# A change to a kernel

A Trainium2 kernel in raw Bass. Each change is traced through the code before it is run; then its result is given, and at the end why.

## The inputs

The reference program's inputs, by name, type and shape:

~~~text
x: float32 [2, 256, 256]
ctx_1024: float32 [2, 4096, 256]
mask_1x1xSxS2_bk1: bool [1, 1, 256, 4096]
L0_xattn_w_q: float32 [256, 256]
L0_xattn_b_q: float32 [256]
L0_xattn_w_k: float32 [256, 256]
L0_xattn_b_k: float32 [256]
L0_xattn_w_v: float32 [256, 256]
L0_xattn_b_v: float32 [256]
L0_xattn_w_o: float32 [256, 256]
L0_xattn_b_o: float32 [256]
L0_attn_Wq: float32 [256, 256]
L0_attn_Wk: float32 [256, 256]
L0_attn_Wv: float32 [512, 256]
L0_attn_Wg: float32 [512, 256]
L0_attn_Wo: float32 [256, 512]
L0_attn_gnorm_w: float32 [128]
L0_ffn_gate_w: float32 [256, 8]
L0_ffn_gate_b: float32 [8]
L0_ffn_expert_w: float32 [8, 256, 256]
L0_ffn_expert_b: float32 [8, 256]
~~~

## The kernel

This version passes the check below. Parts that the changes do not touch are left out, as marked.

~~~python
from contextlib import ExitStack, contextmanager
import numpy as np
import concourse.bass as bass
from concourse import mybir
F32 = mybir.dt.float32
BF16 = mybir.dt.bfloat16
I32 = mybir.dt.int32
U8 = mybir.dt.uint8
U16 = mybir.dt.uint16
ALU = mybir.AluOpType
ACT = mybir.ActivationFunctionType
AXX = mybir.AxisListType.X
AXXY = mybir.AxisListType.XY
P = 128
NB = 2
NQ = 256
D = 256
NKEY = 4096
NBLK = NKEY // P
NH, DK = 16, 16
QT = NQ // P
TT = NB * QT
KIN = D // P
KB = 7
CH = KB * P
HC = CH // 2
G = 4
# ... lines 28 to 30 left out
PADV = 32
# ... lines 32 to 36 left out
K_PART = (0, 1, 2, 0, 1, 0)
Q_PART = (0, 0, 0, 1, 1, 2)
NPROD = len(K_PART)
MROW = NPROD * DK
KROWS = MROW + 3
HF = P // DK
HIDDEN = -1e30
# ... lines 44 to 47 left out
NE = 8
# ... lines 49 to 51 left out
TILES = QT * G
NT = STAGES * TILES
# ... lines 54 to 63 stand in the diff
        st, i = divmod(m, TILES)
        if m < FIRST_TILES:
            out.append(-1)
        elif st == 1:
            out.append((m - FIRST_TILES) // 2)
# ... lines 69 to 72 left out
TILES_AT = {n: [m for m in range(NT) if TILE_STEP[m] == n] for n in range(-1, NU)}
# ... lines 74 to 82 left out
A0, QB, S0, OB, XB = 0, 2, 4, 6, 7
# ... lines 84 to 91 left out
PER = {"k_ready": 8, "k_hi": 4, "k_rest": 4, "k_taken": 4, "k_mid": 4, "k_cut": 4, "v_ready": NVP + 2, "v_evac": NVP + 2,
       "max_ready": NT, "max_read": NT, "diff_ready": STAGES,
       "max_cut": STAGES, "alpha_ready": STAGES, "rows_turned": STAGES, "mrows_ready": STAGES, "score_ready": 2 * NU,
       "prob_ready": 2 * NU, "prob_used": NU, "outT_ready": STAGES, "out_turned": STAGES, "scaled": STAGES,
       "combined": STAGES, "hide_ready": 1, "pad_taken": 1, "masks_loaded": 32, "ctx_loaded0": 16, "ctx_loaded1": 16,
       "mrows_loaded0": 8 * STAGES, "mrows_loaded1": 8 * STAGES,
# ... lines 98 to 107 left out
AT_BANKS = (0, 1, 5, 6)
# ... lines 109 to 112 left out
PAIR_BANKS = (5, 6, 1, 7)
RET_BANKS = (1, 7, 3, 4)
class Chunk:
    def __init__(self, sems, it, loop):
        self.sems, self.it, self.loop = sems, it, loop
        self.ring = GENERAL_RING if loop else RING
        self.ring_at = {what: n for n, what in enumerate(self.ring)}
    def __getitem__(self, name):
# ... lines 121 to 126 stand in the diff
        return S0 if n in (1, 2) and not self.loop else self.pair("k", n)
    def value_bank(self, n):
        return (S0 if self.loop else OB) + n % 2
def build(nc, a):
    with ExitStack() as ctx:
        def sb(name, shape, dt=F32):
            return ctx.enter_context(nc.sbuf_tensor(name, shape, dt))
        def sem(name):
            return ctx.enter_context(nc.semaphore(name))
        ident = sb("ident", [P, P])
# ... lines 137 to 139 left out
        x_in = sb("x_in", [P, TT, D])
        xbo = sb("xbo", [P, TT, D])
        xn = sb("xn", [P, TT, D])
        xnT = sb("xnT", [P, KIN, TT * P])
        wq = sb("wq", [P, KIN, D])
        wk = sb("wk", [P, KIN, D])
# ... lines 146 to 148 left out
        bq4 = sb("bq4", [P, KIN])
        bk = sb("bk", [P, KIN])
# ... lines 151 to 177 left out
        mask_all = sb("mask_all", [P, QT, NKEY], U8)
# ... lines 179 to 181 left out
        ctxT = sb("ctxT", [P, NB, KIN, CH])
# ... lines 183 to 186 left out
        k_full = sb("k_full", [P, 2, CH])
        kpart = sb("kpart", [P, KIN, 3, CH], BF16)
        kstack = sb("kstack", [P, NB, NH, CH], BF16)
        qstack = sb("qstack", [P, NH, NB, NQ], BF16)
        vals = sb("vals", [P, NB, KB, VROW])
        prob = sb("prob", [P, PROBS, 2 * NQ])
# ... lines 193 to 200 left out
        mrows = sb("mrows", [3 * G, 2, NQ], BF16)
        acc = sb("acc", [P, STAGES, TILES, E1])
        rsum = sb("rsum", [P, STAGES, TILES])
        stats = sb("stats", [P, TT, 6])
# ... lines 205 to 212 left out
        nw = sb("nw", [P, 4, QT * RH])
        sumsq = sb("sumsq", [P, TT, RH])
# ... lines 215 to 221 stand in the diff
        sums = w_late[:, 0:half].bitcast(U16)
        sums2 = w_late[:, half:half + half // 2].bitcast(U16)
# ... lines 224 to 245 left out
        squares = late1[:, 5120:6144].rearrange("p (t c) -> p t c", t=2)
        at_tok = late2[:, 0:TT * D].rearrange("p (t c) -> p t c", t=TT)
# ... lines 248 to 263 stand in the diff
            eng.sem_inc(s["settled"], 1)
        @contextmanager
        def each_window(eng, count):
            with eng.Fori(0, NCH) as it:
                with eng.If(it < count):
                    yield Chunk(loop_sems, it, True)
        def loops_done(eng, count):
            eng.wait_ge(s["windows_added"], count + 1)
        def is_fast(eng):
            eng.wait_ge(s["fast_ready"], 1)
# ... lines 274 to 280 stand in the diff
                             ).then_inc(loaded, 16)
# ... lines 282 to 312 stand in the diff
                sp.dma_start(qstack[MROW:KROWS, G * g:G * g + G, b, :], mrows[:, st % 2, :]).then_inc(c[f"mrows_loaded{st % 2}"], 16)
            def late_weights():
                sp.dma_start(w_ret[:, :, :], a["w_ret"].rearrange("(c p) n -> p c n", p=P)).then_inc(s["late_loaded"], 16)
                sp.dma_start(w_reto[:, :, :], a["w_reto"].rearrange("(c p) n -> p c n", p=P)).then_inc(s["late_loaded"], 16)
            def late_constants():
                sp.dma_start(bo_row[:, :], a["bo"].rearrange("(a n) -> a n", a=1).to_broadcast([P, D])).then_inc(s["w_loaded"], 16)
                sp.dma_start(wo[:, :, :], a["wo"].rearrange("(c p) n -> p c n", p=P)).then_inc(s["wo_loaded"], 16)
# ... lines 320 to 325 left out
                sp.dma_start(gb_row[:, :], a["gb"].rearrange("(a n) -> a n", a=1).to_broadcast([P, NE])).then_inc(s["late_loaded"], 16)
            def late_experts():
                sp.dma_start(w_exp[0], a["w_exp"][:, 0:P, :].rearrange("e p n -> p e n")).then_inc(s["late_loaded"], 16)
                sp.dma_start(w_exp[1], a["w_exp"][:, P:2 * P, :].rearrange("e p n -> p e n")).then_inc(s["late_loaded"], 16)
            def write_out():
                for t in range(TT):
                    sp.wait_ge(s["pair_read"], NE * (t + 1))
# ... lines 333 to 346 stand in the diff
                load_rows(only, 1)
                stack_keys(only, 2)
                load_rows(only, 2)
                stack_keys(only, 3)
# ... lines 351 to 357 stand in the diff
                late_experts()
                for st in range(5, STAGES):
                    load_rows(only, st)
                write_out()
            with sp.If(fast < 1):
                sp.dma_start(index[:, :], a["index"]).then_inc(s["index_loaded"], 16)
                sp.wait_ge(s["more_ready"], 2)
# ... lines 365 to 388 left out
        def _(pool):
            for where in (onesb[:, :], ones[:, :], vals[:, :, :, :]):
                pool.memset(where, 1.0).then_inc(s["const_ready"], 1)
            pool.memset(signs[:, 0:1], 1.0)
            pool.memset(signs[:, 1:2], -1.0)
# ... lines 394 to 414 stand in the diff
                    pool.wait_ge(*c.at(f"k_stacked{n - 2}", 96))
# ... lines 416 to 433 stand in the diff
                settle(pool)
                pool.wait_ge(*c.at("masks_loaded", 32))
                settle(pool)
                for kt in range(KB):
                    keys = slice(kt * P, (kt + 1) * P)
                    if kt < W0_OWN:
                        pool.tensor_scalar(hide_q[:, :, keys], mask_q[:, :, keys], HIDDEN, None, ALU.mult)
                        ins = pool.tensor_scalar(hide_k[:, kt, :], mask_k[:, kt, :], HIDDEN, None, ALU.mult)
                    else:
                        pool.tensor_scalar(hide_q[:, :, keys], mask_q[:, :, keys], pad[:, 0:1], HIDDEN, ALU.add, ALU.mult)
                        ins = pool.tensor_scalar(hide_k[:, kt, :], mask_k[:, kt, :], pad[:, 0:1], HIDDEN, ALU.add, ALU.mult)
                ins.then_inc(c["hide_ready"], 1)
# ... lines 446 to 453 stand in the diff
                keys_cut(only, 2)
                keys_cut(only, 3)
                stream_and_bias()
            with pool.If(fast < 1):
                pool.wait_ge(s["more_ready"], 2)
                count = pool.value_load(n_windows[0:1, 0:1], min_val=1, max_val=NCH)
                pool.wait_ge(s["pad_copied"], 1)
# ... lines 461 to 472 left out
        def _(pe):
            def warm_up(count, where):
                for _ in range(count):
# ... lines 476 to 498 stand in the diff
            def take_pair(c, kind, n):
                at = c.ring_at[kind, n]
                if at >= 2:
                    if c.loop:
# ... lines 503 to 528 stand in the diff
                        mm = pe.matmul(out[:, (k - blocks[0]) * D:(k - blocks[0] + 1) * D], ctxT[:, b, i, k * P:(k + 1) * P], wv[:, i, :],
                                       start=(i == 0), stop=(i == KIN - 1))
                mm.then_inc(c["v_ready"], 1)
            def values(c, n):
                if n == 0:
                    pe.wait_ge(s["wv_loaded"], 16)
                if n >= 2:
                    pe.wait_ge(*c.at("v_evac", n - 1))
                value_blocks(c, 0, range(2 * n, min(2 * n + 2, KB)), bank[:, c.value_bank(n), :])
# ... lines 538 to 540 left out
            def max_tile(c, m):
                st, i = divmod(m, TILES)
# ... lines 543 to 555 stand in the diff
                        pe.wait_ge(s["hide_first"], 2)
                pair = take_pair(c, "m", m)
                h = G * g + j
                for half_ in range(2):
                    out = bank[:, pair + half_, 0:HC]
                    hides = c.loop or half_ == 0
                    mm = pe.matmul(out, qstack[0:MROW, h, b, qt * P:(qt + 1) * P], kstack[0:MROW, b, h, half_ * HC:(half_ + 1) * HC],
                                   start=True, stop=not hides, skip_group_check=True)
                    if c.loop:
                        mm = pe.matmul(out, identb[:, :], hide_q[:, qt, half_ * HC:(half_ + 1) * HC], start=False, stop=True, skip_group_check=True)
                    elif half_ == 0:
                        pe.matmul(out[:, 0:P], identb[:, :], hide_q0[:, qt, :], start=False, stop=True, skip_group_check=True)
                mm.then_inc(c["max_ready"], 1)
# ... lines 569 to 575 left out
            def turn_rows(c, st):
                pe.wait_ge(*c.at("max_cut", st + 1))
                take_last_bank(c, "rows", st)
                for qt in range(QT):
                    mm = pe.transpose(xbank_b[0:3 * G, qt * P:(qt + 1) * P],
                                      mpart[:, st % 2, qt, :, :].rearrange("p c h -> p (c h)"), identb[:, :])
                mm.then_inc(c["rows_turned"], 1)
            def turn_outputs(c, st):
                pe.wait_ge(*c.at("outT_ready", st + 1))
                take_last_bank(c, "out", st)
                for qt in range(QT):
                    mm = pe.transpose(bank[:, XB, qt * P:(qt + 1) * P], outT[:, st % 2, qt * P:(qt + 1) * P], ident[:, :])
                mm.then_inc(c["out_turned"], 1)
            def scores(c, u, jj):
                st, kt = divmod(u, KB)
                b, g = divmod(st, NG)
                n = 2 * u + jj
                if n >= 2:
# ... lines 594 to 601 stand in the diff
                    h = G * g + 2 * jj + hh
                    mm = pe.matmul(out[:, hh * NQ:(hh + 1) * NQ], kstack[0:KROWS, b, h, kt * P:(kt + 1) * P], qstack[0:KROWS, h, b, :],
                                   start=(hh == 0 or not hides), stop=not hides, skip_group_check=True)
                if hides:
                    hidden = hide_k[:, kt, :] if c.loop else hide_k0[:, :]
                    mm = pe.matmul(out, identb[:, :], hidden.unsqueeze(1).to_broadcast([P, 2, NQ]),
                                   start=False, stop=True, skip_group_check=True)
                mm.then_inc(c["score_ready"], 1)
            def weighted(c, u):
# ... lines 611 to 615 left out
                for j in range(G):
                    e = (G * g + j) * E1
                    mm = pe.matmul(bank[32 * j:32 * j + PADV, OB, 0:NQ], vals[:, b, kt, e:e + PADV],
# ... lines 619 to 621 left out
            def steps(c):
                pe.wait_ge(s["ones_loaded"], 16)
                for n in range(NU):
                    st, kt = divmod(n, KB)
                    tiles = list(TILES_AT[n])
# ... lines 627 to 686 left out
            def tail_of_all():
# ... lines 688 to 825 left out
                pair(3, 0)
# ... lines 827 to 839 stand in the diff
                for i in range(2 * LATE // ODD_LATE):
                    pe.matmul(bank[0:1, OB, 0:ODD_LATE], signs[:, 0:1], shown[:, i * ODD_LATE:(i + 1) * ODD_LATE],
                              start=(i == 0), stop=(i == 2 * LATE // ODD_LATE - 1), skip_group_check=True)
            def odd_early():
                pe.wait_ge(s["odd_ready"], 2)
                for i in range(EARLY // 2 // ODD_EARLY):
                    pe.matmul(bank[0:1, OB, ODD_LATE:ODD_ALL], signs[:, 1:2], hidden_early[:, i * ODD_EARLY:(i + 1) * ODD_EARLY],
                              start=(i == 0), stop=(i == EARLY // 2 // ODD_EARLY - 1), skip_group_check=True)
# ... lines 848 to 866 stand in the diff
                tail_of_all()
            turns.clear()
            sides.clear()
            with pe.If(fast < 1):
                pe.wait_ge(s["seen_ready"], 1)
                pe.matmul(bank[0:1, XB, 0:NBLK], ones[:, 0:1], flags[:, :], start=True, stop=True).then_inc(s["seen_summed"], 1)
                pe.wait_ge(s["pad_ready"], 1)
# ... lines 874 to 897 left out
        def _(act):
# ... lines 899 to 901 left out
            act.dma_start(mask_q0[:, :, :], a["mask"][:, FIRST * P:(FIRST + 1) * P].rearrange("(t p) k -> p t k", p=P)).then_inc(s["first_masks"], 16)
            act.dma_start(mask_k0[:, :], a["maskT"][FIRST * P:(FIRST + 1) * P, :]).then_inc(s["first_masks"], 16)
            act.wait_ge(s["ident_ready"], 16)
            act.copy(identb[:, :], ident[:, :]).then_inc(s["ident_ready"], 1)
            act.wait_ge(s["bias_loaded"], 32)
            act.mul(bq4[:, :], bq[:, :], DK ** -0.5).then_inc(s["bias_ready"], 1)
            act.wait_ge(s["bias_ready"], 1)
# ... lines 909 to 939 stand in the diff
                    b, blocks, src = 0, range(2 * n, min(2 * n + 2, KB)), bank[:, c.value_bank(n), :]
                else:
                    pair = c.pair("v", n - NVP)
                    b, blocks, src = 1, range(4 * (n - NVP), min(4 * (n - NVP) + 4, KB)), bank[:, pair:pair + 2, :].rearrange("p b k -> p (b k)")
                nk = len(blocks)
                act.copy(vals[:, b, blocks[0]:blocks[0] + nk, 0:NH * E1].rearrange("p k (h e) -> p k h e", e=E1)[:, :, :, 0:DK],
                         src[:, 0:nk * D].rearrange("p (k h d) -> p k h d", k=nk, h=NH)).then_inc(c["v_evac"], 1)
            def rows_out(c, st):
                act.wait_ge(*c.at("rows_turned", st + 1))
                if st >= 2:
                    if c.loop:
                        settle(act)
                    act.wait_ge(*c.at(f"mrows_loaded{st % 2}", 16 * (st // 2)))
                act.copy(mrows[:, st % 2, :], xbank_b[0:3 * G, 0:NQ]).then_inc(c["mrows_ready"], 1)
# ... lines 954 to 959 left out
            def outputs_out(c, st):
# ... lines 961 to 965 left out
                act.copy(outT[:, st % 2, :], bank[:, OB, 0:NQ]).then_inc(c["outT_ready"], 1)
            def exps(c, n):
                u, jj = divmod(n, 2)
                act.wait_ge(*c.at("score_ready", n + 1))
                if jj == 0 and u >= 3:
                    if c.loop:
# ... lines 972 to 978 stand in the diff
                    exps(c, 2 * n)
                    exps(c, 2 * n + 1)
                    if n in LATER and not c.loop:
                        kind, i = LATER[n]
                        (keys_out if kind == "k" else values_out)(c, i if kind == "k" else NVP + i)
# ... lines 984 to 1065 left out
                take_weights(2)
                take_weights(3)
# ... lines 1068 to 1098 stand in the diff
                tail_of_all()
            takes.clear()
            with act.If(fast < 1):
                act.wait_ge(s["pad_spread"], 1)
                act.copy(pads[:, :], bank[:, OB, 0:NCH]).then_inc(s["pad_copied"], 1)
                act.wait_ge(s["more_ready"], 2)
# ... lines 1105 to 1121 left out
        def _(dve):
# ... lines 1123 to 1128 left out
            def pre(ins, wait=True):
                then("dve_pre", ins, wait)
# ... lines 1131 to 1142 left out
            def normalize(which, src, tiles, done, between=(), scale=1.0):
                t0, m = tiles[0], len(tiles)
                for t in tiles:
                    then(which, dve.bn_aggr(moments[:, t, :], stats[:, t, :]), t == tiles[-1])
                if scale == 1.0:
                    then(which, dve.tensor_scalar(nw[:, 0, 0:m], moments[:, t0:t0 + m, 1], EPS, None, ALU.add))
                else:
                    then(which, dve.tensor_scalar(nw[:, 0, 0:m], moments[:, t0:t0 + m, 1], scale ** -2, EPS * scale ** -2, ALU.mult, ALU.add))
                rsqrt(which, nw[:, 0, 0:m], nw[:, 1, 0:m], nw[:, 2, 0:m], nw[:, 3, 0:m], between)
                for t in tiles:
                    dve.tensor_scalar(xn[:, t, :], src[:, t, :], moments[:, t, 0:1], nw[:, 3, t - t0:t - t0 + 1],
                                      ALU.subtract, ALU.mult).then_inc(s[done], 1)
            def layernorms(which, src, tiles, done, between=()):
                for t in tiles:
# ... lines 1157 to 1202 stand in the diff
                pre(dve.memset(mrun[:, :, :], FLOOR_NEG), False)
                pre(dve.memset(wnd[:, :, :], 1.0))
# ... lines 1205 to 1212 left out
                dve.tensor_scalar(flags[:, :], blocks[:, :], ALL_HIDDEN - 0.5, None, ALU.is_lt).then_inc(s["seen_ready"], 1)
# ... lines 1214 to 1225 left out
                dve.tensor_scalar(n_windows[:, :], wnd[:, 11, 0:1], 1.0, None, ALU.max).then_inc(s["more_ready"], 1)
# ... lines 1227 to 1232 left out
                dve.tensor_scalar(chunk_list[:, :], first_of[:, :], 1.0, 0.0, ALU.subtract, ALU.max).then_inc(s["more_ready"], 1)
# ... lines 1234 to 1267 left out
            def combine(c, st):
                src = bank[:, XB, 0:NQ].rearrange("p (i e) -> p i e", e=PADV)[:, :, 0:E1]
                if c.loop:
                    dve.wait_ge(*c.at("scaled", st + 1))
                    settle(dve)
                    dve.wait_ge(*c.at("out_turned", st + 1))
# ... lines 1274 to 1280 stand in the diff
                for n in range(NU):
                    for m in TILES_AT[n]:
# ... lines 1283 to 1468 left out
    mask = np.ascontiguousarray(g["mask_1x1xSxS2_bk1"].reshape(NQ, NKEY))
# ... lines 1470 to 1492 left out
~~~

## The check

Each version is built for the chip and then run in the instruction-level simulator with its race detector on. The run must end, and the outputs must be finite and agree with the reference within bounds. A version can fail by a data race, a semaphore race, a deadlock, NaN or inf, wrong values, a read of memory that it has not written, or a refusal by the build. The simulator fills memory that was never written with NaN and refuses most reads of bytes that still belong to an earlier tile. The race detector takes semaphore waits and drains, with what follows from them, as order. Queue order serves between TensorE's matmuls and transposes, except in the row-tile case below; on another engine it does not order a compute instruction's write after an earlier compute instruction's read, whatever the distance. It also counts as data races, when nothing orders them, two engines on one PSUM bank and 32-partition quadrant, reads included; two matmuls from different row tiles of one tiling mode into one bank and quadrant; and two Pool instructions in which different Q7 cores both read or both write the same 16 partitions, the cores being counted from each operand's start partition. A wait on an engine's compute instruction covers its earlier compute instructions. Most reads of SBUF or PSUM bytes last written under another tensor's name are refused, padding included.

## Change 1, to the kernel above

~~~diff
--- before.py
+++ after.py
@@ -54,10 +54,10 @@
 NU = STAGES * KB
 NVP = 4
 PROBS = 6
-WARM_UP, KEEP_WARM = 34, 3
-ODD_LATE, ODD_EARLY, ODD_AT = 256, 200, 7
+WARM_UP = 14
+ODD_LATE, ODD_EARLY = 256, 200
 ODD_ALL = ODD_LATE + ODD_EARLY
-FIRST_TILES = 10
+FIRST_TILES = 12
 def tile_steps():
     out = []
     for m in range(NT):
@@ -121,6 +121,10 @@
         return self.sems[name]
     def at(self, name, n):
         return self.sems[name], (self.it * PER[name] + n if self.loop else n)
+    def key(self, name, n):
+        if self.loop:
+            return self.at(name, n + 1)
+        return self.at(name, n) if n else (self.sems["first_" + name], 1)
     def pair(self, kind, n):
         return A0 + 2 * (self.ring_at[kind, n] % 2)
     def key_banks(self, n):
@@ -215,7 +219,7 @@
         kpart_room = kpart[:, :, :, :].rearrange("p f c k -> p (f c k)")
         qparts = [room[:, 0:3 * TT * P // 2].bitcast(BF16).rearrange("p (c t) -> p c t", c=3)
                   for room in (xbo[:, :, :].rearrange("p t c -> p (t c)"), acc[:, :, :, :].rearrange("p s i e -> p (s i e)"))]
-        q_rest = prob[:, :, :].rearrange("p a b -> p (a b)")[:, 0:KIN * TT * P].rearrange("p (f t) -> p f t", f=KIN)
+        q_rest = prob[:, :, :].rearrange("p a b -> p (a b)")[:, 0:KIN * TT * P].rearrange("p (n q) -> p n q", n=NB * KIN)
         w_ret = w_late[:, 0:KIN * (2 * D + 2 * NV)].rearrange("p (c n) -> p c n", c=KIN)
         w_reto = w_late[:, KIN * (2 * D + 2 * NV):].rearrange("p (c n) -> p c n", c=NV // P)
         half = NKEY // 4
@@ -248,16 +252,17 @@
         y_tok = late2[:, 1024:1024 + TT * NV].rearrange("p (t c) -> p t c", t=TT)
         bank = ctx.enter_context(nc.psum_tensor("bank", [P, 8, 512], F32))
         xbank_b = bank[:, XB, :].bitcast(BF16)
-        names = """x_loaded index_loaded wk_loaded wq_loaded wv_loaded w_loaded wo_loaded late_loaded const_ready ident_ready ones_loaded
-            bias_loaded first_masks bias_ready xnT_ready xnT_evac q_ready q_hi q_taken q_mid q_cut q_stacked0 q_stacked0b q_stacked1 dve_pre xn_ready
-            ctx_half k_half hide_first early_summed odd_ready odd_summed odd_counted fast_ready seen_ready seen_summed more_ready pad_ready pad_spread pad_copied
+        names = """x_loaded x_second index_loaded wk_loaded wq_loaded wv_loaded w_loaded wo_loaded late_loaded const_ready ident_ready ones_loaded
+            bias_loaded first_masks bias_ready xnT_ready xnT_evac q_ready q0_hi q0_taken q0_mid q0_cut q_taken q_hi q_rested q_mid q_cut dve_pre xn_ready
+            ctx_half k_half k2_half hide_first early_summed odd_ready odd_summed odd_counted fast_ready seen_ready seen_summed more_ready pad_ready pad_spread pad_copied
             xbo_ready at_ready at_half o_ready x1_taken n2_ready n3_ready turned turn_taken
             proj_ready v_taken tanh_ready rope_read rope_ready gated_ready att_ready att_done ret_ready
             sq_ready y_ready side_ready side_taken neg_max exp_ready w_ready pair_ready pair_read
             dve_post out_written settled windows_added""".split()
         s = {n: sem(n) for n in names}
+        q_stacked = [sem(f"q_stacked{n}") for n in range(NB * KIN)]
         mask_loaded = [sem(f"mask_loaded{t}") for t in range(QT)]
-        only = Chunk({n: sem(n) for n in PER}, 0, False)
+        only = Chunk({n: sem(n) for n in [*PER, *("first_k_" + n for n in ("hi", "taken", "mid", "cut"))]}, 0, False)
         loop_sems = {n: sem(f"loop_{n}") for n in PER}
         block = ctx.enter_context(nc.Block())
         def settle(eng):
@@ -274,7 +279,10 @@
             return eng.value_load(all_fast[0:1, 0:1], min_val=0, max_val=1)
         @block.sync
         def _(sp):
-            sp.dma_start(x_in[:, :, :], a["x"].rearrange("(t p) c -> p t c", p=P)).then_inc(s["x_loaded"], 16)
+            def load_x(b, loaded):
+                tiles = slice(QT * b, QT * b + QT)
+                sp.dma_start(x_in[:, tiles, :], a["x"][b * NQ:(b + 1) * NQ, :].rearrange("(t p) c -> p t c", p=P)).then_inc(loaded, 16)
+            load_x(0, s["x_loaded"])
             sp.dma_start(wk[:, :, :], a["wk"].rearrange("(c p) n -> p c n", p=P)).then_inc(s["wk_loaded"], 16)
             def load_ctx(b, keys, loaded):
                 sp.dma_start(ctxT[:, b, :, keys], a["ctxT"][b, :, FIRST * P + keys.start:FIRST * P + keys.stop].rearrange("(f p) k -> p f k", p=P)
@@ -282,31 +290,29 @@
             load_ctx(0, slice(0, HC), s["ctx_half"])
             load_ctx(0, slice(HC, CH), only["ctx_loaded0"])
             sp.dma_start(wq[:, :, :], a["wq"].rearrange("(c p) n -> p c n", p=P)).then_inc(s["wq_loaded"], 16)
+            load_x(1, s["x_second"])
             sp.dma_start(wv[:, :, :], a["wv"].rearrange("(c p) n -> p c n", p=P)).then_inc(s["wv_loaded"], 16)
+            for t in range(QT):
+                sp.dma_start(mask_all[:, t, :], a["mask"][t * P:(t + 1) * P, :]).then_inc(mask_loaded[t], 16)
             sp.wait_ge(s["const_ready"], 1)
             sp.dma_start(kstack[MROW:KROWS, :, :, :].rearrange("r b h k -> r (b h k)").rearrange("r (n k) -> r n k", k=512),
                          onesb[:, :].unsqueeze(1).to_broadcast([3, NB * NH * CH // 512, 512])).then_inc(s["ones_loaded"], 16)
             def stack_keys(c, n, parts=(0, 1, 2)):
                 b, f = divmod(n, KIN)
                 for part in parts:
-                    sp.wait_ge(*c.at(("k_hi", "k_mid", "k_cut")[part], n + 1))
+                    sp.wait_ge(*c.key(("k_hi", "k_mid", "k_cut")[part], n))
                     for i in range(NPROD):
                         if K_PART[i] == part:
                             sp.dma_start(kstack[i:MROW:NPROD, b, f * HF:(f + 1) * HF, :], kpart[:, f, part, :]).then_inc(c[f"k_stacked{n}"], 16)
-            def stack_queries(f, b, parts):
-                for part in parts:
-                    sp.wait_ge(s[("q_hi", "q_mid", "q_cut")[part]], f + 1)
-                    for i in range(NPROD):
-                        if Q_PART[i] == part:
-                            sp.dma_start(qstack[i:MROW:NPROD, f * HF:(f + 1) * HF, b, :], qparts[f][:, part, b * NQ:(b + 1) * NQ]
-                                         ).then_inc(s["q_stacked0b" if b else "q_stacked0"], 16)
-            def stack_second_queries():
-                for part in range(3):
-                    sp.wait_ge(s[("q_hi", "q_mid", "q_cut")[part]], 2)
-                    for i in range(NPROD):
-                        if Q_PART[i] == part:
-                            sp.dma_start(qstack[i:MROW:NPROD, HF:NH, :, :].rearrange("r h b q -> r h (b q)"),
-                                         qparts[1][:, part, :]).then_inc(s["q_stacked1"], 16)
+            def stack_queries(n, ready):
+                b, f = divmod(n, KIN)
+                for part, (name, value) in enumerate(ready):
+                    if name:
+                        sp.wait_ge(s[name], value)
+                        for i in range(NPROD):
+                            if Q_PART[i] == part:
+                                sp.dma_start(qstack[i:MROW:NPROD, f * HF:(f + 1) * HF, b, :], qparts[f][:, part, b * NQ:(b + 1) * NQ]
+                                             ).then_inc(q_stacked[n], 16)
             def load_rows(c, st):
                 b, g = divmod(st, NG)
                 sp.wait_ge(*c.at("mrows_ready", st + 1))
@@ -333,14 +339,12 @@
                     sp.dma_start(a["out"][t * P:(t + 1) * P, :], x_in[:, t, :]).then_inc(s["out_written"], 16)
                 sp.wait_ge(s["out_written"], 16 * TT)
             stack_keys(only, 0)
-            stack_queries(0, 0, (1, 2))
-            for t in range(QT):
-                sp.dma_start(mask_all[:, t, :], a["mask"][t * P:(t + 1) * P, :]).then_inc(mask_loaded[t], 16)
+            stack_queries(0, ((None, 0), ("q0_mid", 1), ("q0_cut", 1)))
             load_ctx(1, slice(0, CH), only["ctx_loaded1"])
-            stack_keys(only, 1, (0, 1))
-            stack_second_queries()
-            stack_queries(0, 1, (0, 1, 2))
-            stack_keys(only, 1, (2,))
+            stack_queries(1, (("q_hi", 1), ("q_mid", 1), ("q_cut", 1)))
+            stack_keys(only, 1)
+            for n in (2, 3):
+                stack_queries(n, (("q_hi", n), ("q_mid", n), ("q_cut", n)))
             fast = is_fast(sp)
             with sp.If(fast > 0):
                 late_weights()
@@ -351,7 +355,7 @@
                 late_constants()
                 load_rows(only, 3)
                 load_rows(only, 4)
-                sp.wait_ge(*only.at("k_taken", 4))
+                sp.wait_ge(*only.key("k_taken", 3))
                 sp.wait_ge(*only.at("v_evac", NVP + 2))
                 sp.wait_ge(*only.at("k_stacked2", 96))
                 sp.wait_ge(*only.at("k_stacked3", 96))
@@ -394,21 +398,14 @@
             pool.memset(minus[:, :], -1.0)
             pool.memset(limit[:, :], 1.0 - NQ * EARLY).then_inc(s["const_ready"], 1)
             pool.wait_ge(s["const_ready"], 4)
-            pool.wait_ge(s["q_taken"], 2)
-            pool.tensor_copy(qparts[1][:, 1, :], q_rest[:, 1, :]).then_inc(s["q_mid"], 1)
-            pool.wait_ge(s["q_mid"], 2)
-            pool.tensor_tensor(qparts[1][:, 2, :], q_rest[:, 1, :], qparts[1][:, 1, :], ALU.subtract).then_inc(s["q_cut"], 1)
             for t in range(QT):
                 pool.wait_ge(mask_loaded[t], 16)
             pool.tensor_copy(shown_late[:, :, :], mask_all[:, :, (FIRST + 1) * P:NKEY]).then_inc(s["odd_ready"], 1)
             pool.tensor_copy(hidden_early[:, :], mask_all[:, 1, EARLY // 2:EARLY]).then_inc(s["odd_ready"], 1)
-            pool.wait_ge(*only.at("k_mid", 2))
-            pool.tensor_tensor(kpart[:, 1, 2, :], k_full[:, 1, :], kpart[:, 1, 1, :], ALU.subtract).then_inc(only["k_cut"], 1)
-            fast = is_fast(pool)
             def keys_cut(c, n):
                 f = n % KIN
                 full = k_full[:, n % 2, :]
-                pool.wait_ge(*c.at("k_taken", n + 1))
+                pool.wait_ge(*c.key("k_taken", n))
                 if c.loop:
                     settle(pool)
                 if n >= 2:
@@ -416,18 +413,34 @@
                     if c.loop:
                         settle(pool)
                 pool.tensor_copy(kpart[:, f, 0, :], full).then_inc(c["k_hi"], 1)
-                pool.wait_ge(*c.at("k_hi", n + 1))
+                pool.wait_ge(*c.key("k_hi", n))
                 if c.loop:
                     settle(pool)
                 pool.tensor_tensor(full, full, kpart[:, f, 0, :], ALU.subtract).then_inc(c["k_rest"], 1)
-                pool.wait_ge(*c.at("k_rest", n + 1 if c.loop else n - 1))
+                pool.wait_ge(*c.key("k_rest", n))
                 if c.loop:
                     settle(pool)
                 pool.tensor_copy(kpart[:, f, 1, :], full).then_inc(c["k_mid"], 1)
-                pool.wait_ge(*c.at("k_mid", n + 1))
+                pool.wait_ge(*c.key("k_mid", n))
                 if c.loop:
                     settle(pool)
                 pool.tensor_tensor(kpart[:, f, 2, :], full, kpart[:, f, 1, :], ALU.subtract).then_inc(c["k_cut"], 1)
+            def queries_cut(n):
+                b, f = divmod(n, KIN)
+                full, part = q_rest[:, n, :], qparts[f][:, :, b * NQ:(b + 1) * NQ]
+                pool.wait_ge(s["q_taken"], n)
+                pool.tensor_copy(part[:, 0, :], full).then_inc(s["q_hi"], 1)
+                pool.wait_ge(s["q_hi"], n)
+                pool.tensor_tensor(full, full, part[:, 0, :], ALU.subtract).then_inc(s["q_rested"], 1)
+                pool.wait_ge(s["q_rested"], n)
+                pool.tensor_copy(part[:, 1, :], full).then_inc(s["q_mid"], 1)
+                pool.wait_ge(s["q_mid"], n)
+                pool.tensor_tensor(part[:, 2, :], full, part[:, 1, :], ALU.subtract).then_inc(s["q_cut"], 1)
+            queries_cut(1)
+            keys_cut(only, 1)
+            queries_cut(2)
+            queries_cut(3)
+            fast = is_fast(pool)
             def hide_all(c):
                 pool.tensor_copy(pad[:, :], pads[:, bass.ds(c.it, 1)]).then_inc(c["pad_taken"], 1)
                 pool.wait_ge(*c.at("pad_taken", 1))
@@ -446,8 +459,9 @@
             def stream_and_bias():
                 pool.wait_ge(s["w_loaded"], 16)
                 pool.wait_ge(s["x_loaded"], 16)
-                pool.wait_ge(s["q_stacked0"], 96)
-                pool.wait_ge(s["q_stacked0b"], 96)
+                pool.wait_ge(s["x_second"], 16)
+                pool.wait_ge(q_stacked[0], 96)
+                pool.wait_ge(q_stacked[2], 96)
                 for t in range(TT):
                     pool.tensor_tensor(xbo[:, t, :], x_in[:, t, :], bo_row[:, :], ALU.add).then_inc(s["xbo_ready"], 1)
             with pool.If(fast > 0):
@@ -476,23 +490,29 @@
                     pe.matmul(bank[:, where, 0:P], ones[:, :], ones[:, :], start=True, stop=True)
             pe.wait_ge(s["const_ready"], 2)
             warm_up(WARM_UP, S0)
-            def turn_first():
-                pe.wait_ge(s["ident_ready"], 16)
-                for t in range(TT):
-                    pe.wait_ge(s["xn_ready"], t + 1)
+            def turn_first(b):
+                if b == 0:
+                    pe.wait_ge(s["ident_ready"], 16)
+                else:
+                    pe.wait_ge(*only.key("k_taken", 1))
+                for t in range(QT):
+                    pe.wait_ge(s["xn_ready"], QT * b + t + 1)
                     for f in range(KIN):
-                        mm = pe.transpose(bank[:, S0 + f, t * P:(t + 1) * P], xn[:, t, f * P:(f + 1) * P], ident[:, :])
+                        mm = pe.transpose(bank[:, S0, f * NQ + t * P:f * NQ + (t + 1) * P], xn[:, QT * b + t, f * P:(f + 1) * P], ident[:, :])
                 mm.then_inc(s["xnT_ready"], 1)
-            def queries():
-                pe.wait_ge(s["wq_loaded"], 16)
-                pe.wait_ge(s["xnT_evac"], KIN)
-                for f in range(KIN):
-                    for i in range(KIN):
-                        mm = pe.matmul(bank[:, QB + f, :], wq[:, i, f * P:(f + 1) * P], xnT[:, i, :], start=(i == 0), stop=(i == KIN - 1))
-                    mm.then_inc(s["q_ready"], 1)
+            def queries(n):
+                b, f = divmod(n, KIN)
+                if n == 0:
+                    pe.wait_ge(s["wq_loaded"], 16)
+                pe.wait_ge(s["xnT_evac"], b + 1)
+                out = bank[:, S0 + 1, f * NQ:(f + 1) * NQ] if b else bank[:, QB + f, 0:NQ]
+                for i in range(KIN):
+                    mm = pe.matmul(out, wq[:, i, f * P:(f + 1) * P], xnT[:, i, b * NQ:(b + 1) * NQ], start=(i == 0), stop=(i == KIN - 1),
+                                   skip_group_check=True)
+                mm.then_inc(s["q_ready"], 1)
             def release(c, kind, n):
                 if kind == "k":
-                    return c.at("k_taken", n + 1)
+                    return c.key("k_taken", n)
                 if kind == "v":
                     return c.at("v_evac", NVP + n + 1)
                 return c.at("max_read", n + 1)
@@ -503,26 +523,23 @@
                         settle(pe)
                     pe.wait_ge(*release(c, *c.ring[at - 2]))
                 return c.pair(kind, n)
+            def keys_half(c, n, h):
+                b, f = divmod(n, KIN)
+                if c.loop:
+                    settle(pe)
+                if n == 0 and h == 0 and not c.loop:
+                    pe.wait_ge(s["ctx_half"], 16)
+                else:
+                    pe.wait_ge(*c.at(f"ctx_loaded{b}", 16))
+                for i in range(KIN):
+                    mm = pe.matmul(bank[:, c.key_banks(n) + h, 0:HC], wk[:, i, f * P:(f + 1) * P], ctxT[:, b, i, h * HC:(h + 1) * HC],
+                                   start=(i == 0), stop=(i == KIN - 1))
+                mm.then_inc(c["k_ready"], 1)
             def keys(c, n):
-                b, f = divmod(n, KIN)
                 if c.loop or n in (0, 3):
                     take_pair(c, "k", n)
-                elif n == 1:
-                    pe.wait_ge(s["xnT_evac"], KIN)
-                else:
-                    pe.wait_ge(*c.at("k_taken", 2))
-                if c.loop:
-                    settle(pe)
-                banks = c.key_banks(n)
                 for h in range(2):
-                    if n == 0 and h == 0 and not c.loop:
-                        pe.wait_ge(s["ctx_half"], 16)
-                    else:
-                        pe.wait_ge(*c.at(f"ctx_loaded{b}", 16))
-                    for i in range(KIN):
-                        mm = pe.matmul(bank[:, banks + h, 0:HC], wk[:, i, f * P:(f + 1) * P], ctxT[:, b, i, h * HC:(h + 1) * HC],
-                                       start=(i == 0), stop=(i == KIN - 1))
-                    mm.then_inc(c["k_ready"], 1)
+                    keys_half(c, n, h)
             def value_blocks(c, b, blocks, out):
                 for k in blocks:
                     for i in range(KIN):
@@ -543,13 +560,14 @@
                 b, g = divmod(st, NG)
                 qt, j = divmod(i, G)
                 if i == 0:
-                    pe.wait_ge(s["q_stacked1" if g >= 2 else "q_stacked0b" if b else "q_stacked0"], 96)
+                    pe.wait_ge(q_stacked[2 * b + g // 2], 96)
                     pe.wait_ge(*c.at(f"k_stacked{2 * b + g // 2}", 96))
                     if c.loop:
                         settle(pe)
                 if m == 0:
                     pe.wait_ge(s["ident_ready"], 16 + 1)
-                    pe.wait_ge(s["q_taken"], KIN)
+                    pe.wait_ge(s["q0_taken"], 1)
+                    pe.wait_ge(s["q_taken"], 1)
                     if c.loop:
                         pe.wait_ge(*c.at("hide_ready", 1))
                     else:
@@ -594,8 +612,10 @@
                     pe.wait_ge(*c.at("prob_ready", n - 1))
                 elif c.loop:
                     pe.wait_ge(*c.at("v_evac", NVP))
+                elif jj == 0:
+                    pe.wait_ge(s["k2_half"], 1)
                 else:
-                    pe.wait_ge(*c.at("k_taken", 3))
+                    pe.wait_ge(*c.key("k_taken", 2))
                 out = bank[:, S0 + jj, :]
                 hides = c.loop or kt == 0
                 for hh in range(2):
@@ -827,13 +847,6 @@
                 biases(3)
                 for pr in range(1, 4):
                     pair(3, pr)
-            pe.wait_ge(s["wk_loaded"], 16)
-            keys(only, 0)
-            turn_first()
-            queries()
-            keys(only, 1)
-            values(only, 0)
-            values(only, 1)
             def odd_late():
                 pe.wait_ge(s["odd_ready"], 1)
                 shown = shown_late.rearrange("p t k -> p (t k)")
@@ -848,19 +861,38 @@
                 pe.wait_ge(s["early_summed"], 2)
                 pe.matmul(bank[0:1, OB, ODD_ALL:ODD_ALL + 2], minus[:, :], early_sums[:, :], start=True, stop=True,
                           skip_group_check=True).then_inc(s["odd_summed"], 1)
-            for m in range(FIRST_TILES):
-                max_tile(only, m)
-                if m < 2:
-                    values(only, m + 2)
-                elif m < ODD_AT:
-                    if m == 2:
-                        pe.wait_ge(*only.at("v_evac", NVP))
-                    warm_up(KEEP_WARM, OB)
-                elif m == ODD_AT:
-                    odd_late()
+            pe.wait_ge(s["wk_loaded"], 16)
+            keys(only, 0)
+            turn_first(0)
+            queries(0)
+            queries(1)
+            keys(only, 1)
+            values(only, 0)
+            values(only, 1)
+            max_tile(only, 0)
+            values(only, 2)
+            max_tile(only, 1)
+            values(only, 3)
+            max_tile(only, 2)
+            turn_first(1)
+            max_tile(only, 3)
+            queries(2)
+            max_tile(only, 4)
+            queries(3)
+            max_tile(only, 5)
+            pe.wait_ge(*only.at("v_evac", NVP))
+            odd_late()
+            max_tile(only, 6)
+            odd_early()
+            max_tile(only, 7)
+            keys_half(only, 2, 0)
             turn_rows(only, 0)
-            odd_early()
-            keys(only, 2)
+            max_tile(only, 8)
+            max_tile(only, 9)
+            pe.wait_ge(s["q_taken"], 3)
+            keys_half(only, 2, 1)
+            max_tile(only, 10)
+            max_tile(only, 11)
             fast = is_fast(pe)
             with pe.If(fast > 0):
                 steps(only)
@@ -909,31 +941,38 @@
             act.wait_ge(s["first_masks"], 32)
             act.activation(hide_q0[:, :, :], mask_q0[:, :, :], ACT.Copy, scale=HIDDEN).then_inc(s["hide_first"], 1)
             act.activation(hide_k0[:, :], mask_k0[:, :], ACT.Copy, scale=HIDDEN).then_inc(s["hide_first"], 1)
-            def turn_out():
-                act.wait_ge(s["xnT_ready"], 1)
-                for f in range(KIN):
-                    act.copy(xnT[:, f, :], bank[:, S0 + f, :]).then_inc(s["xnT_evac"], 1)
-            def queries_high(f):
-                act.wait_ge(s["q_ready"], f + 1)
-                act.activation(qparts[f][:, 0, :], bank[:, QB + f, :], ACT.Identity, bias=bq4[:, f:f + 1]).then_inc(s["q_hi"], 1)
-                if f == 0:
-                    act.wait_ge(s["q_hi"], 1)
-                    for i in range(NPROD):
-                        if Q_PART[i] == 0:
-                            act.dma_start(qstack[i:MROW:NPROD, 0:HF, 0, :], qparts[0][:, 0, 0:NQ]).then_inc(s["q_stacked0"], 16)
-            def keys_out(c, n):
+            def turn_out(b):
+                act.wait_ge(s["xnT_ready"], b + 1)
+                act.copy(xnT[:, :, b * NQ:(b + 1) * NQ], bank[:, S0, :].rearrange("p (f q) -> p f q", f=KIN)).then_inc(s["xnT_evac"], 1)
+            def queries_high():
+                act.wait_ge(s["q_ready"], 1)
+                act.activation(qparts[0][:, 0, 0:NQ], bank[:, QB, 0:NQ], ACT.Identity, bias=bq4[:, 0:1]).then_inc(s["q0_hi"], 1)
+                act.wait_ge(s["q0_hi"], 1)
+                for i in range(NPROD):
+                    if Q_PART[i] == 0:
+                        act.dma_start(qstack[i:MROW:NPROD, 0:HF, 0, :], qparts[0][:, 0, 0:NQ]).then_inc(q_stacked[0], 16)
+            def queries_out(n):
+                b, f = divmod(n, KIN)
+                act.wait_ge(s["q_ready"], 4 if b else n + 1)
+                src = bank[:, S0 + 1, f * NQ:(f + 1) * NQ] if b else bank[:, QB + f, 0:NQ]
+                act.activation(q_rest[:, n, :], src, ACT.Identity, bias=bq4[:, f:f + 1]).then_inc(s["q_taken"], 1)
+            def keys_half_out(c, n, h):
                 f = n % KIN
-                banks = c.key_banks(n)
-                for h in range(2):
-                    act.wait_ge(*c.at("k_ready", 2 * n + h + 1))
+                act.wait_ge(*c.at("k_ready", 2 * n + h + 1))
+                if c.loop:
+                    settle(act)
+                if n >= 2 and h == 0:
+                    act.wait_ge(*c.key("k_cut", n - 2))
                     if c.loop:
                         settle(act)
-                    if n >= 2 and h == 0:
-                        act.wait_ge(*c.at("k_cut", n - 1))
-                        if c.loop:
-                            settle(act)
-                    ins = act.activation(k_full[:, n % 2, h * HC:(h + 1) * HC], bank[:, banks + h, 0:HC], ACT.Identity, bias=bk[:, f:f + 1])
-                ins.then_inc(c["k_taken"], 1)
+                ins = act.activation(k_full[:, n % 2, h * HC:(h + 1) * HC], bank[:, c.key_banks(n) + h, 0:HC], ACT.Identity, bias=bk[:, f:f + 1])
+                if h:
+                    ins.then_inc(c["k_taken"], 1)
+                elif n == 2 and not c.loop:
+                    ins.then_inc(s["k2_half"], 1)
+            def keys_out(c, n):
+                for h in range(2):
+                    keys_half_out(c, n, h)
             def values_out(c, n):
                 act.wait_ge(*c.at("v_ready", n + 1))
                 if n < NVP:
@@ -972,7 +1011,8 @@
                         settle(act)
                     act.wait_ge(*c.at("prob_used", u - 2))
                 if n == 0:
-                    act.wait_ge(s["q_cut"], KIN)
+                    act.wait_ge(s["q0_cut"], 1)
+                    act.wait_ge(s["q_cut"], 3)
                 act.activation(prob[:, n % PROBS, :], bank[:, S0 + jj, :], ACT.Exp).then_inc(c["prob_ready"], 1)
             def steps(c):
                 for n in range(NU):
@@ -1068,31 +1108,29 @@
             for h in range(2):
                 act.wait_ge(*only.at("k_ready", h + 1))
                 act.activation(kpart[:, 0, 0, h * HC:(h + 1) * HC], bank[:, only.key_banks(0) + h, 0:HC], ACT.Identity,
-                               bias=bk[:, 0:1]).then_inc(only["k_hi"] if h else s["k_half"], 1)
-            turn_out()
-            queries_high(0)
-            queries_high(1)
-            act.wait_ge(*only.at("k_ready", 4))
-            act.activation(kpart[:, 1, 0, :].rearrange("p (h k) -> p h k", h=2), bank[:, S0:S0 + 2, 0:HC], ACT.Identity,
-                           bias=bk[:, 1:2]).then_inc(only["k_hi"], 1)
+                               bias=bk[:, 0:1]).then_inc(only["first_k_hi"] if h else s["k_half"], 1)
+            turn_out(0)
+            queries_high()
+            queries_out(1)
+            keys_out(only, 1)
             act.wait_ge(s["const_ready"], 4)
-            values_out(only, 0)
-            values_out(only, 1)
-            act.wait_ge(*only.at("k_taken", 2))
-            act.copy(kpart[:, 1, 1, :], k_full[:, 1, :]).then_inc(only["k_mid"], 1)
-            values_out(only, 2)
-            values_out(only, 3)
+            for n in range(NVP):
+                values_out(only, n)
+            turn_out(1)
+            queries_out(2)
+            queries_out(3)
             for t, n in enumerate((EARLY, EARLY // 2)):
                 act.wait_ge(mask_loaded[t], 16)
                 act.activation(unread[:, t * EARLY:t * EARLY + n], mask_all[:, t, 0:n], ACT.Copy, accum_out=early_sums[:, t:t + 1]).then_inc(s["early_summed"], 1)
-            rows_out(only, 0)
-            act.wait_ge(*only.at("mrows_ready", 1))
-            act.dma_start(qstack[MROW:KROWS, 0:G, 0, :], mrows[:, 0, :]).then_inc(only["mrows_loaded0"], 16)
             act.wait_ge(s["odd_summed"], 1)
             act.activation(odd_row[:, 0:ODD_ALL + 2], bank[0:1, OB, 0:ODD_ALL + 2], ACT.Copy, accum_out=any_odd[:, :]).then_inc(s["odd_counted"], 1)
             act.wait_ge(s["odd_counted"], 1)
             act.activation(all_fast[:, :], any_odd[:, :], ACT.Relu, scale=-1.0, bias=limit[:, :]).then_inc(s["fast_ready"], 1)
-            keys_out(only, 2)
+            keys_half_out(only, 2, 0)
+            rows_out(only, 0)
+            act.wait_ge(*only.at("mrows_ready", 1))
+            act.dma_start(qstack[MROW:KROWS, 0:G, 0, :], mrows[:, 0, :]).then_inc(only["mrows_loaded0"], 16)
+            keys_half_out(only, 2, 1)
             fast = is_fast(act)
             with act.If(fast > 0):
                 steps(only)
@@ -1157,46 +1195,46 @@
                     then(which, dve.bn_stats(stats[:, t, :], src[:, t, :]), t == tiles[-1])
                 normalize(which, src, tiles, done, between)
                 dve.wait_ge(s[done], tiles[-1] + 1)
-            dve.wait_ge(s["x_loaded"], 16)
-            for t in range(TT):
-                pre(dve.bn_stats(stats[:, t, :], x_in[:, t, :]), t == TT - 1)
-            normalize("dve_pre", x_in, range(TT), "xn_ready", scale=DK ** -0.5)
+            def first_layernorm(b):
+                tiles = range(QT * b, QT * b + QT)
+                dve.wait_ge(s["x_second" if b else "x_loaded"], 16)
+                for t in tiles:
+                    pre(dve.bn_stats(stats[:, t, :], x_in[:, t, :]), t == tiles[-1])
+                normalize("dve_pre", x_in, tiles, "xn_ready", scale=DK ** -0.5)
+            first_layernorm(0)
             dve.wait_ge(s["bias_loaded"], 32)
             rest = k_full[:, 0, :]
             for h in range(2):
                 part = slice(h * HC, (h + 1) * HC)
                 if h:
-                    dve.wait_ge(*only.at("k_hi", 1))
+                    dve.wait_ge(*only.key("k_hi", 0))
                 else:
                     dve.wait_ge(s["k_half"], 1)
                 ins = dve.scalar_tensor_tensor(rest[:, part], bank[:, only.key_banks(0) + h, 0:HC], bk[:, 0:1], kpart[:, 0, 0, part], ALU.add, ALU.subtract)
-            ins.then_inc(only["k_taken"], 1)
-            dve.wait_ge(*only.at("k_taken", 1))
-            dve.tensor_copy(kpart[:, 0, 1, :], rest).then_inc(only["k_mid"], 1)
-            dve.wait_ge(*only.at("k_mid", 1))
-            dve.tensor_tensor(kpart[:, 0, 2, :], rest, kpart[:, 0, 1, :], ALU.subtract).then_inc(only["k_cut"], 1)
-            for f in range(KIN):
-                dve.wait_ge(s["q_hi"], f + 1)
-                dve.scalar_tensor_tensor(q_rest[:, f, :], bank[:, QB + f, :], bq4[:, f:f + 1], qparts[f][:, 0, :],
-                                         ALU.add, ALU.subtract).then_inc(s["q_taken"], 1)
-                if f == 0:
-                    dve.wait_ge(s["q_taken"], 1)
-                    dve.tensor_copy(qparts[0][:, 1, :], q_rest[:, 0, :]).then_inc(s["q_mid"], 1)
-                    dve.wait_ge(s["q_mid"], 1)
-                    dve.tensor_tensor(qparts[0][:, 2, :], q_rest[:, 0, :], qparts[0][:, 1, :], ALU.subtract).then_inc(s["q_cut"], 1)
-            dve.wait_ge(*only.at("k_hi", 2))
-            dve.scalar_tensor_tensor(k_full[:, 1, :].rearrange("p (h k) -> p h k", h=2), bank[:, S0:S0 + 2, 0:HC], bk[:, 1:2],
-                                     kpart[:, 1, 0, :].rearrange("p (h k) -> p h k", h=2), ALU.add, ALU.subtract).then_inc(only["k_taken"], 1)
+            ins.then_inc(only["first_k_taken"], 1)
+            dve.wait_ge(*only.key("k_taken", 0))
+            dve.tensor_copy(kpart[:, 0, 1, :], rest).then_inc(only["first_k_mid"], 1)
+            dve.wait_ge(*only.key("k_mid", 0))
+            dve.tensor_tensor(kpart[:, 0, 2, :], rest, kpart[:, 0, 1, :], ALU.subtract).then_inc(only["first_k_cut"], 1)
+            part = qparts[0][:, :, 0:NQ]
+            dve.wait_ge(s["q0_hi"], 1)
+            dve.scalar_tensor_tensor(q_rest[:, 0, :], bank[:, QB, 0:NQ], bq4[:, 0:1], part[:, 0, :], ALU.add, ALU.subtract).then_inc(s["q0_taken"], 1)
+            dve.wait_ge(s["q0_taken"], 1)
+            dve.tensor_copy(part[:, 1, :], q_rest[:, 0, :]).then_inc(s["q0_mid"], 1)
+            dve.wait_ge(s["q0_mid"], 1)
+            dve.tensor_tensor(part[:, 2, :], q_rest[:, 0, :], part[:, 1, :], ALU.subtract).then_inc(s["q0_cut"], 1)
+            first_layernorm(1)
             def start_again():
-                dve.wait_ge(*only.at("k_taken", 3))
-                dve.wait_ge(*only.at("k_cut", 2))
+                dve.wait_ge(*only.key("k_taken", 2))
+                dve.wait_ge(*only.key("k_cut", 1))
+                dve.wait_ge(s["q_cut"], 3)
                 dve.wait_ge(*only.at("v_evac", NVP))
                 dve.wait_ge(*only.at("ctx_loaded1", 16))
                 dve.wait_ge(*only.at("mrows_loaded0", 16))
                 for n in range(KIN):
                     dve.wait_ge(*only.at(f"k_stacked{n}", 96))
-                for name in ("q_stacked0", "q_stacked0b", "q_stacked1"):
-                    dve.wait_ge(s[name], 96)
+                for n in range(NB * KIN):
+                    dve.wait_ge(q_stacked[n], 96)
                 dve.wait_ge(s["ones_loaded"], 16)
                 dve.wait_ge(s["odd_ready"], 2)
                 pre(dve.memset(acc[:, :, :, :], 0.0), False)
@@ -1274,7 +1312,8 @@
                     dve.tensor_tensor(acc[:, st, :, :], acc[:, st, :, :], src, ALU.add).then_inc(c["combined"], 1)
                 else:
                     if st == 0:
-                        dve.wait_ge(s["q_stacked1"], 96)
+                        dve.wait_ge(q_stacked[1], 96)
+                        dve.wait_ge(q_stacked[3], 96)
                     dve.wait_ge(*c.at("out_turned", st + 1))
                     dve.tensor_copy(acc[:, st, :, :], src).then_inc(c["combined"], 1)
             def steps(c):
~~~

### Trace

1. The diff in order.
   - Constants: `WARM_UP` 14 and `FIRST_TILES` 12; `KEEP_WARM` and `ODD_AT` go.
   - `Chunk.key`: outside the loop, n = 0 maps to `first_*` and n maps to count n.
   - `q_rest` is recut into four [P, 256] pieces. New semaphores: `x_second`, `q0_*`, `q_rested`, `k2_half`, `q_stacked[4]`, `first_k_*`.
   - SP: x loads in two halves, mask loads move earlier, and queries are stacked per (b, f).
   - Pool: `keys_cut` uses `key`, `queries_cut` is new, and `stream_and_bias` waits change.
   - PE: `turn_first(b)`, `queries(n)` and `keys_half`, with a new issue order. Score waits are split.
   - ACT: `turn_out(b)`, `queries_out` and `keys_half_out`, reordered.
   - DVE: `first_layernorm(b)`, key 0 and query 0 cuts. `start_again` and `combine` waits change.

2. `key` counts. `first_k_hi` comes from ACT, and `first_k_taken`, `first_k_mid` and `first_k_cut` from DVE. `only["k_taken"]` is now incremented only by ACT: n=1 gives 1, n=2 gives 2, n=3 gives 3. Pool alone raises `k_hi`, `k_rest`, `k_mid` and `k_cut`, again 1, 2, 3. `start_again` waits `k_taken` 2, and SP waits 3 before the closing block. `first_k_rest` does not exist, but `key("k_rest", 0)` is never asked outside the loop. In the loop `key` gives n+1, as the replaced waits did. Each semaphore has one incrementing engine, so the counts hold.

3. `q_rest` is `prob[0:1024]`, n=4 by q=256, so it fills prob slots 0 and 1. DVE writes n=0 and ACT writes 1, 2, 3. Does Exp overwrite live pieces? `exps` n=0 waits `q0_cut` 1 and `q_cut` 3. The latter is Pool's last subtraction of n=3, which covers Pool's earlier reads. Closed.

4. `q_stacked`. For n=0, ACT issues three DMAs (part 0) and SP issues two plus one: 6 × 16 = 96. For n=1..3, SP issues six each, 96. SP waits `q_hi`, `q_mid` and `q_cut` at n, raised by Pool in order 1, 2, 3. `max_tile` waits `q_stacked[2*b+g//2]`. xbo holds `qparts[0]`, and Pool waits 0 and 2 before writing it. acc holds `qparts[1]`, and `combine` waits 1 and 3. Every aliased buffer is guarded.

5. PSUM banks on PE, early part. `turn_first(0)` writes bank 4 at columns f·256+t·128, covering 0..511. ACT evacuates it, giving `xnT_evac` 1. `queries(0)` writes bank 2 and `queries(1)` bank 3, after that wait. `keys(1)` uses banks 4 and 5. The removed `xnT_evac` wait is replaced by the one in `queries`, earlier on the same PE queue. DVE reads bank 2 only after `q0_hi`, ACT's read of that bank, while ACT has moved to bank 3, so no two readers meet. `max_tile(0)` waits `q0_taken` 1 and `q_taken` 1, freeing both banks.

6. Banks 4 and 5, second batch. `turn_first(1)` waits `k_taken` 1, which follows ACT's reads of both halves. It writes bank 4. `queries(2)` waits `xnT_evac` 2 and writes bank 5 columns 0..255; `queries(3)` writes 256..511. Could ACT read bank 5 while PE writes the second half? `act.wait_ge(s["q_ready"], 4 if b else n + 1)` closes this. The start flag of `queries(3)` clears bits of a completed group only, which per the Trainium skill's PSUM page leaves the data intact. `keys_half(2,0)` takes bank 4, already evacuated. `keys_half(2,1)` takes bank 5 after `q_taken` 3, ACT's last read of it.

7. Scores. u=0, jj=0 writes bank 4 after `k2_half`, raised by ACT on reading bank 4. jj=1 writes bank 5 after `k_taken` 2. Correct pairing.

8. DVE scratch. The second `first_layernorm` rewrites `nw[:, 3]`, last read by the two xn operations of the first. Unlike `layernorms`, it has no closing wait on `xn_ready`. Is that a write after read with nothing between? DVE waits `first_k_taken` 1, from a DVE instruction issued after those reads, and later `q0_taken` and `q0_mid`. A wait covers the engine's earlier ones, so this closes. Statistics and moments are indexed per tile, hence disjoint.

9. `k_full` and `kpart`. `keys_half_out(2,0)` waits `first_k_cut`, DVE's last read of `k_full` 0. For n=3 it waits `k_cut` 1. Pool's n=2 cut waits `k_stacked0` 96 before rewriting `kpart` 0. Pool rewrites `k_full` 1 in place, and the next ACT write of it waits `k_cut` 1.

10. Banks 6 and 7. Values 0..3 alternate 6 and 7, with n=2 waiting `v_evac` 1 and n=3 waiting 2. `v_evac` 4 is waited before `odd_late` on bank 6. `turn_rows(0)` on bank 7 comes after it. `KEEP_WARM` matmuls into bank 6 disappear, so nothing is lost.

11. Deadlock between ACT and PE. ACT: values 0..3, `turn_out(1)`, queries 2 and 3, early sums, the `odd_summed` wait, key half 0, rows, key half 1. PE: tiles 0-2 with values, `turn_first(1)`, queries, `odd_late`, `odd_early` (needs `early_summed` 2, issued by ACT before its `odd_summed` wait), tile 7, `keys_half` 0, rows, tiles 8, 9, `keys_half` 1, tiles 10, 11. Each matches in order. DVE reaches max reading after `first_layernorm(1)`, which needs only `x_second`. Pool's mask waits depend on SP loads issued before any wait, and `queries_cut(1)` needs `q_taken` 1 from early ACT work. No cycle.

12. `turn_rows(0)` now precedes tiles 8 to 11 on PE and waits `max_cut` 1. If DVE cut stage 0 only after all the first tiles, PE would stop. The DVE cutting lines are left out. Tiles 0..7 complete stage 0, and nothing printed ties the cut to later ones.

13. Tile steps. m=12, 13 give step 0 and 14, 15 give step 1. Tiles 8..11 are stage 1 (b=0, g=1) and need `q_stacked[0]` and `k_stacked0`, already met. The ring lines are left out; `release` values still match the increments.

14. Pool's `shown_late` copy no longer follows `q_taken`. Its storage is left out, and no printed line shows a conflict.

15. Forecast: nothing printed fails. The riskiest new access is PE's reuse of bank 5 for the second queries and then key 2. It is closed by `k_taken` 1, `q_ready` 4 and `q_taken` 3. Remaining doubt lies in the omitted DVE cut order and the omitted aliases.

Verdict before the run: it passes the check (chance of passing: 79 in 100).

### Result

The version passed the check. It also gave the right result on a Trainium2 chip.

## Why change 1 passed

A near version failed with a data race:

~~~text
PsumBankConflict: PSUM bank conflict (core 0): Activation READ(bank) and the earlier PE WRITE(bank) both use PSUM bank 5, partitions 0-31, and nothing orders them: the earlier instruction is PE instruction #67 and engine Activation is only synchronized with PE instructions through #62.
Prior Instruction I-702 :  PE Matmult out=[dt.float32@bank_set+2816:[[4096, 128], [1, 256]]] in=[dt.float32@xnT_set+768:[[1024, 128], [1, 256]], dt.float32@wq_set+384:[[512, 128], [1, 128]]] start_tensor_calc=False stop_tensor_calc=True tile_size=(128, 128) tile_position=(0, 0)  update:S[q_ready]++1
[cut]
~~~

From that version to this one:

~~~diff
--- before.py
+++ after.py
@@ -954,5 +954,5 @@
             def queries_out(n):
                 b, f = divmod(n, KIN)
-                act.wait_ge(s["q_ready"], n + 1)
+                act.wait_ge(s["q_ready"], 4 if b else n + 1)
                 src = bank[:, S0 + 1, f * NQ:(f + 1) * NQ] if b else bank[:, QB + f, 0:NQ]
                 act.activation(q_rest[:, n, :], src, ACT.Identity, bias=bq4[:, f:f + 1]).then_inc(s["q_taken"], 1)
~~~

The tightest place is PSUM bank 5 in the second query batch. For b = 1, both `queries(2)` and `queries(3)` write `bank[:, S0 + 1, f * NQ:(f + 1) * NQ]`, the two halves of bank 5, and each raises `q_ready` by 1. ACT then reads the first half in `queries_out(2)`. The line `act.wait_ge(s["q_ready"], 4 if b else n + 1)` makes ACT wait for all four increments, so both PE writes are done before ACT touches the bank.

The near version waited for `n + 1`, which is 3 for n = 2. Its message names a PE matmul into `bank_set+2816`: 5 × 512 + 256, the second half of bank 5, with `wq_set+384` (i = 1, f = 1). That is the last matmul of `queries(3)`, PE #67, while Activation was synchronized only through #62. The columns are disjoint from those ACT reads, yet the bank and partitions are the same. The check counts two engines on one bank and quadrant as a race, and the Trainium skill's PSUM page says the same pair collides on the chip.

Bank 5's later reuse is held by `pe.wait_ge(s["q_taken"], 3)` before `keys_half(only, 2, 1)`, and its earlier reuse by the `k_taken` wait in `turn_first(1)`.

The trace in hindsight. Step 6 decided it: it asked whether ACT could read bank 5 while PE wrote the second half, and closed that with the `q_ready` 4 wait, exactly what the near version lacked.



Steps 12, 13 and 14 rested on left-out lines: the DVE cut order, the ring, and the storage of `shown_late`. The simulator pass settles that none of them fails in the check. The chip run gave the right result.

To carry over. When two matmul groups are packed into halves of one PSUM bank, check that the other engine's first read of either half waits for the last write to both, or that the write to the second half waits for the read of the first, since disjoint columns do not separate two engines in one bank and quadrant.
